# A change to a kernel

A Trainium2 kernel in Tile for eight cores. Each change is traced through the code before it is run; then its result is given, and at the end why.

## The inputs

From the reference program:

~~~python
kernel_name = 'mk_adj_resnorm_d1_adj_r2_f5d0a5'
_drawn_inputs = setup_float32
def setup_float32(seed: int=0):
    np.random.seed(seed)
    _w = jnp.asarray
    def _rec_inputs():
        import jax
        import jax.numpy as jnp
        _gk = jax.random.key(0)
        x = 7.22e-05 + 1 * jax.random.normal(jax.random.fold_in(_gk, 1), (8, 2048, 128), jnp.float32)
        _a = jax.random.bernoulli(jax.random.fold_in(_gk, 2), 0.00195312, (2048, 2048))
        _a = jnp.logical_or(_a, jnp.swapaxes(_a, -1, -2))
        _a = jnp.logical_or(_a, jnp.eye(2048, dtype=bool))
        _af = _a.astype(jnp.float32)
        _af = _af * jax.random.uniform(jax.random.fold_in(_gk, 3), (2048, 2048), jnp.float32, 0.05, 0.119748)
        adj = _af
        return (x, adj)
    x, adj = _rec_inputs()
    def _L0_gnn_setup():
        import jax, jax.numpy as jnp
        import numpy as np
        B, N, F_IN, F_OUT = (8, 2048, 128, 128)
        key = jax.random.key(0)
        k1, k2, k3 = jax.random.split(key, 3)
        H = jax.random.normal(k1, (B, N, F_IN), dtype=jnp.float32)
        W = jax.random.normal(k2, (F_IN, F_OUT), dtype=jnp.float32) * (1.0 / np.sqrt(F_IN))
        A = jax.random.normal(k3, (N, N), dtype=jnp.float32) * (1.414 * np.sqrt(2.0 / (N + N)))
        return {'H': H, 'W': W, 'A': A}
    _L0_gnn_all = _L0_gnn_setup()
    _L0_gnn_in = {k: v for k, v in _L0_gnn_all.items() if k in ('W',)}
    del _L0_gnn_all
    return {'x': x, 'adj': adj, 'L0_gnn_W': _L0_gnn_in['W']}
def setup_float32(seed=0):
    import zlib
    import numpy as np
    out = dict(_drawn_inputs(seed))
    spreads = {}
    factors = {}
    for name, (base, spread) in spreads.items():
        noise = np.random.default_rng([zlib.crc32(name.encode()), seed]).standard_normal(out[name].shape)
        drawn = base * np.exp(spread * noise) if base else spread * noise
        out[name] = jnp.asarray(drawn.astype(out[name].dtype))
    for name, factor in factors.items():
        out[name] = (out[name] * factor).astype(out[name].dtype)
    return out
def setup_inputs():
    return {k: jnp.asarray(v).astype(jnp.bfloat16) for k, v in setup_float32(0).items()}
~~~

## The kernel

This version passes the check below.

~~~python
from concourse import bass, mybir
from concourse.libnrt import (
    CoreAddress,
    get_dma_mask_from_physical,
    logical_to_physical_core_id,
)
from concourse.masks import make_identity
BF = mybir.dt.bfloat16
F32 = mybir.dt.float32
ACT = mybir.ActivationFunctionType
ALU = mybir.AluOpType
AX = mybir.AxisListType
ET = mybir.EngineType
P, K, NB, B, F, J = 128, 16, 256, 8, 128, 2
EPS = 1e-5
FMAX = 3.4028234663852886e38
PARTS = [[(0, 4)], [(4, 8), (8, 12), (12, 16)]]
KP = [(c[0][0], c[-1][1]) for c in PARTS]
XG = [[(0, 2), (2, 4), (4, 7)], [(0, 1), (1, 2), (2, 4), (4, 6), (6, 7)]]
ON_ACT = [[0, 1], [4, 5, 6, 8, 9, 10, 12, 13]]
def input_shard_spec():
    return {}
def kernel(tc, ins, outs):
    nc = tc.nc
    x, adj, w = ins["x"], ins["adj"], ins["L0_gnn_W"]
    out = outs[0]
    groups = [list(range(8))]
    sync_dep = mybir.DependencyInfo(mybir.DependencyClass.Sync, mybir.DependencyReason.DATA)
    nosync_dep = mybir.DependencyInfo(mybir.DependencyClass.NoSync, mybir.DependencyReason.DATA)
    with (
        tc.sbuf_pool(name="sb", bufs=1) as sb,
        tc.sbuf_pool(name="wk", bufs=3) as wk,
        tc.psum_pool(name="pz", bufs=1) as pz,
        tc.psum_pool(name="po", bufs=3) as po,
        tc.psum_pool(name="pd", bufs=1) as pd,
    ):
        dall = [sb.tile([P, 8, k1 - k0], F32, name=f"dall{i}") for i, (k0, k1) in enumerate(KP)]
        half = [[0, 1, 2, 3], [4, 5, 6, 7]]
        recv = [[sb.tile([P, 4, J * F], BF, name=f"recv{b}_{h}") for h in range(2)] for b in range(B)]
        with (
            tc.collective(
                replica_groups=groups,
                shared_outs=[d[:] for d in dall] + [r[:] for rr in recv for r in rr],
                sems=3 + B,
            ) as cc,
            tc.manual_schedule(engines={ET.PE}),
        ):
            osem = cc.sems[2:]
            ones = sb.tile([P, NB], BF, name="ones")
            nc.vector.memset(ones[:], 1.0)
            nc.scalar.preload_act_table(ACT.Sqrt)
            def mrows(i):
                return slice(KP[i][0] * P, KP[i][1] * P)
            arow = [[sb.tile([P, (k1 - k0) * P], BF, name=f"arow{i}{j}") for j in range(J)] for i, (k0, k1) in enumerate(KP)]
            acol = [[sb.tile([P, k1 - k0, NB], BF, name=f"acol{k0}") for k0, k1 in ch] for ch in PARTS]
            xown = sb.tile([P, B, J * F], BF, name="xown")
            def load_rows(i, n0):
                for j in range(J):
                    nc.sync.dma_start(out=arow[i][j][:], in_=adj[n0 + j * P : n0 + j * P + P, mrows(i)])
            def load_cols(i, n0):
                kb, ke = KP[i]
                cols = adj[mrows(i), n0 : n0 + NB].rearrange("(p k) n -> p k n", k=ke - kb)
                return [
                    nc.sync.dma_start(out=t[:], in_=cols[:, k0 - kb : k1 - kb]) for (k0, k1), t in zip(PARTS[i], acol[i])
                ]
            xt = [[None] * B for _ in PARTS]
            def load_x(i, b0, b1):
                kb, ke = KP[i]
                t = sb.tile([P, b1 - b0, (ke - kb) * F], BF, name=f"x{i}_{b0}")
                for b in range(b0, b1):
                    xt[i][b] = t[:, b - b0].rearrange("p (k f) -> p k f", f=F)
                return nc.sync.dma_start(
                    out=t[:], in_=x[b0:b1, mrows(i), :].rearrange("b (p k) f -> p b (k f)", k=ke - kb)
                )
            for arm in tc.SwitchCoreId([ET.SP], n=512):
                n0 = (arm.logical % 8) * NB
                load_rows(0, n0)
                load_cols(0, n0)
            load_x(0, *XG[0][0])
            wt = sb.tile([P, F], BF, name="wt")
            late = []
            for arm in tc.SwitchCoreId([ET.SP], n=512):
                n0 = (arm.logical % 8) * NB
                load_rows(1, n0)
                late += load_cols(1, n0)
                late.append(
                    nc.sync.dma_start(
                        out=xown[:],
                        in_=x[:, n0 : n0 + NB, :].rearrange("b (q e) f -> q b (e f)", e=J),
                    )
                )
            nc.sync.dma_start(out=wt[:], in_=w[:, :])
            for b0, b1 in XG[0][1:]:
                load_x(0, b0, b1)
            load_x(1, *XG[1][0])
            later = [load_x(1, b0, b1) for b0, b1 in XG[1][1:]]
            xl = []
            for i in range(len(PARTS)):
                later.append(load_x(i, B - 1, B))
                xl.append(xt[i][B - 1])
            ident = sb.tile([P, P], BF, name="ident")
            make_identity(nc, ident[:])
            def warm(n):
                t = po.tile([P, 512], F32, name="warm", tag="o")
                for _ in range(n):
                    nc.tensor.matmul(
                        t[:, 0:NB], lhsT=ones[:, 0:P], rhs=ones[:], start=True, stop=True, skip_group_check=True
                    )
            dps = pd.tile([P, 512], F32, name="dps")
            zz = [pz.tile([P, 2, NB], F32, name=f"zz{i}") for i in range(4)]
            S, G = [None] * K, [None] * K
            dpart = [sb.tile([P, k1 - k0], F32, name=f"dpart{i}") for i, (k0, k1) in enumerate(KP)]
            def transposes(i):
                kb, ke = KP[i]
                tp = [po.tile([P, 4, NB], BF, name=f"tp{k0}", tag="o") for k0, _ in PARTS[i]]
                for j in range(J):
                    for t, (k0, k1) in zip(tp, PARTS[i]):
                        for k in range(k0, k1):
                            nc.tensor.transpose(
                                t[:, k - k0, j * P : (j + 1) * P], arow[i][j][:, k - kb :: ke - kb], ident[:]
                            )
                return tp
            def symmetric(i, tp):
                kb, ke = KP[i]
                ends = []
                for (k0, k1), t, c in zip(PARTS[i], tp, acol[i]):
                    raw = wk.tile([P, k1 - k0, NB], BF, name="raw")
                    s = sb.tile([P, k1 - k0, NB], BF, name=f"S{k0}")
                    for a in range(0, k1 - k0, 2):
                        add = nc.vector.tensor_tensor(
                            out=raw[:, a : a + 2], in0=t[:, a : a + 2], in1=c[:, a : a + 2], op=ALU.add
                        )
                    for k in range(k0, k1):
                        S[k] = s[:, k - k0]
                        acc = dpart[i][:, k - kb : k - kb + 1]
                        if k in ON_ACT[i]:
                            nc.scalar.activation(out=S[k], in_=raw[:, k - k0], func=ACT.Relu, accum_out=acc)
                        else:
                            last = nc.vector.tensor_scalar(
                                out=S[k], in0=raw[:, k - k0], scalar1=0.0, scalar2=None, op0=ALU.max, op1=ALU.add,
                                accum_out=acc,
                            )
                inc = cc.remote_dma_broadcast_einops(
                    dall[i][:], dpart[i][:], remote_sem=cc.sems[i], repeat="R p f -> S p R f"
                )
                cc.wait_inc(cc.sems[i], inc, acquire=[dall[i][:]])
                return add, last
            def own_sums(i):
                for k in range(*KP[i]):
                    nc.tensor.matmul(
                        dps[:, 0:NB], lhsT=ones[:, 0:P], rhs=S[k], start=k == 0, stop=k == K - 1, skip_group_check=True
                    )
            def scale(i):
                kb, ke = KP[i]
                n = ke - kb
                dg = sb.tile([P, n], F32, name=f"dg{i}")
                nc.vector.tensor_reduce(out=dg[:], in_=dall[i][:].rearrange("p r k -> p k r"), axis=AX.X, op=ALU.add)
                nc.vector.scalar_tensor_tensor(
                    out=dg[:], in0=dg[:], scalar=0.0, in1=dg[:], op0=ALU.is_le, op1=ALU.add
                )
                dr = sb.tile([P, n], F32, name=f"dr{i}")
                nc.scalar.sqrt(dr[:], dg[:])
                dd = sb.tile([P, n], F32, name=f"dd{i}")
                nc.vector.reciprocal(dd[:], dr[:])
                for k in range(kb, ke):
                    G[k] = sb.tile([P, NB], BF, name=f"G{k}")
                    if k % 3 == 2:
                        nc.scalar.activation(out=G[k][:], in_=S[k], func=ACT.Copy, scale=dd[:, k - kb : k - kb + 1])
                    else:
                        nc.vector.tensor_scalar(
                            out=G[k][:], in0=S[k], scalar1=dd[:, k - kb : k - kb + 1], scalar2=None, op0=ALU.mult
                        )
            warm(14)
            tp = transposes(0)
            add0, _ = symmetric(0, tp)
            for ld in late:
                tc.add_manual_dep(ld.ins, add0.ins.name, sync_dep, reason="loads behind the exchange")
            own_sums(0)
            tp = transposes(1)
            scale(0)
            warm(4)
            _, last1 = symmetric(1, tp)
            for ld in later:
                tc.add_manual_dep(ld.ins, last1.ins.name, sync_dep, reason="loads behind the exchange")
            def gemm(i, b, ks=None):
                kb, ke = KP[i]
                z = zz[b % 4][:, b // 4]
                for k in ks or range(kb, ke):
                    nc.tensor.matmul(
                        z, lhsT=xt[i][b][:, k - kb], rhs=G[k][:], start=k == 0 and b < 4, stop=False,
                        skip_group_check=True,
                    )
            for b in range(B - 1):
                gemm(0, b)
            own_sums(1)
            scale(1)
            dn = sb.tile([P, J], F32, name="dn")
            junk = sb.tile([P, P], F32, name="junk")
            for e in range(J):
                dno = nc.vector.scalar_tensor_tensor(
                    out=junk[:], in0=dps[:, e:NB:2], scalar=1.0, in1=ident[:],
                    op0=ALU.mult, op1=ALU.mult, accum_out=dn[:, e : e + 1],
                )
                tc.add_manual_dep(dno.ins, last1.ins.name, nosync_dep, reason="after the exchange's own operand")
            nc.vector.scalar_tensor_tensor(
                out=dn[:], in0=dn[:], scalar=0.0, in1=dn[:], op0=ALU.is_le, op1=ALU.add
            )
            dns = sb.tile([P, J], F32, name="dns")
            nc.scalar.sqrt(dns[:], dn[:])
            epsd = sb.tile([P, J], F32, name="epsd")
            nc.vector.tensor_scalar(out=epsd[:], in0=dn[:], scalar1=EPS, scalar2=None, op0=ALU.mult)
            xs = sb.tile([P, B, J * F], BF, name="xs")
            xs32 = sb.tile([P, B, J * F], F32, name="xs32")
            for e in range(J):
                sl = slice(e * F, (e + 1) * F)
                nc.vector.tensor_scalar(
                    out=xs[:, :, sl], in0=xown[:, :, sl], scalar1=dns[:, e : e + 1], scalar2=-1.0,
                    op0=ALU.mult, op1=ALU.mult,
                )
            for b0, b1 in ((0, 2), (2, B)):
                for e in range(J):
                    sl = slice(e * F, (e + 1) * F)
                    nc.gpsimd.tensor_scalar(
                        out=xs32[:, b0:b1, sl], in0=xown[:, b0:b1, sl], scalar1=dns[:, e : e + 1], scalar2=1.0,
                        op0=ALU.mult, op1=ALU.mult,
                    )
            def ship(b, ob, parts):
                for arm in tc.SwitchCoreId([ET.Pool, ET.SP], n=512):
                    base = arm.logical - arm.logical % 8
                    rank = arm.logical % 8
                    phys0 = logical_to_physical_core_id(base, arm.node_id_4)
                    me = arm.pa.phys % 128
                    h = rank // 4
                    sem = osem[b + (h if b == B - 1 else 0)]
                    for o_ap, r_sl in parts:
                        cc.remote_dma(
                            recv[b][h][:, rank % 4, r_sl], o_ap, remote_sem=sem,
                            pid=CoreAddress.from_physical(phys0).pnc, routing_id=arm.pa.rid,
                            dma_engine_mask=get_dma_mask_from_physical(me, phys0),
                        )
                    if rank == 0:
                        counts = [0, 0]
                        for r_ in range(8):
                            src = logical_to_physical_core_id(base + r_, arm.node_id_4)
                            counts[r_ // 4] += len(parts) * bin(get_dma_mask_from_physical(src, me)).count("1")
                        dst = out[b].rearrange("(h r q e) o -> h q r (e o)", h=2, r=4, e=J)
                        if b == B - 1:
                            for hh in range(2):
                                cc.wait_inc(osem[b + hh], counts[hh], acquire=[recv[b][hh][:]])
                        else:
                            cc.wait_inc(osem[b], sum(counts), acquire=[r[:] for r in recv[b]])
                        for hh in range(2):
                            nc.sync.dma_start(out=dst[hh], in_=recv[b][hh][:])
            def rows(b, y, ycols, es, ob):
                ne = len(es)
                o = po.tile([P, 4, F], F32, name="o", tag="o")
                for i, c in enumerate(ycols):
                    nc.tensor.matmul(o[:, i], lhsT=y[:, c], rhs=wt[:], start=True, stop=True, skip_group_check=True)
                e0, e1 = es[0], es[-1] + 1
                u = wk.tile([P, J, F], F32, name="u")
                nc.vector.scalar_tensor_tensor(
                    out=u[:, 0:ne], in0=o[:, 0:ne], scalar=0.0,
                    in1=xs32[:, b, e0 * F : e1 * F].rearrange("p (e f) -> p e f", f=F),
                    op0=ALU.max, op1=ALU.add,
                )
                st = wk.tile([P, J, 6], F32, name="st")
                mv = wk.tile([P, J, 2], F32, name="mv")
                for i in range(ne):
                    nc.vector.bn_stats(out=st[:, i], in_=u[:, i])
                for i in range(ne):
                    nc.vector.bn_aggr(out=mv[:, i], in_=st[:, i])
                ve = wk.tile([P, J], F32, name="ve")
                nc.vector.tensor_tensor(out=ve[:, 0:ne], in0=mv[:, 0:ne, 1], in1=epsd[:, e0:e1], op=ALU.add)
                sd = wk.tile([P, J], F32, name="sd")
                nc.scalar.sqrt(sd[:, 0:ne], ve[:, 0:ne])
                rs = wk.tile([P, J], F32, name="rs")
                nc.vector.reciprocal(rs[:, 0:ne], sd[:, 0:ne])
                for i in range(ne):
                    nc.vector.tensor_scalar(
                        out=ob[:, i * F : (i + 1) * F], in0=u[:, i], scalar1=mv[:, i, 0:1],
                        scalar2=rs[:, i : i + 1], op0=ALU.subtract, op1=ALU.mult,
                    )
            def finish_batch(b):
                y = wk.tile([P, NB], BF, name="y")
                nc.scalar.mul(y[:], zz[b % 4][:, b // 4], -1.0)
                ob = sb.tile([P, J * F], BF, name=f"ob{b}")
                rows(b, y, [slice(e, NB, 2) for e in range(J)], [0, 1], ob)
                ship(b, ob, [(ob[:], slice(0, J * F))])
            kb, ke = KP[1]
            for b in range(B - 1):
                gemm(1, b, range(kb, kb + 5))
                if b:
                    finish_batch(b - 1)
                gemm(1, b, range(kb + 5, ke))
                for e in range(J):
                    nc.tensor.matmul(
                        zz[b % 4][:, b // 4, e::2], lhsT=xs[:, b, e * F : (e + 1) * F], rhs=ident[:],
                        start=False, stop=e == J - 1, skip_group_check=True,
                    )
            b = B - 1
            parts = []
            def half_gemm(z, e, k0, k1):
                for i, (kb, ke) in enumerate(KP):
                    for k in range(max(k0, kb), min(k1, ke)):
                        nc.tensor.matmul(
                            z, lhsT=xl[i][:, k - kb], rhs=G[k][:, e::2], start=False, stop=k == K - 1,
                            skip_group_check=True,
                        )
            def half_rows(z, e):
                y = wk.tile([P, P], BF, name="yl")
                nc.scalar.mul(y[:], z, -1.0)
                ob = sb.tile([P, F], BF, name=f"obl{e}")
                rows(b, y, [slice(0, P)], [e], ob)
                parts.append((ob[:], slice(e * F, (e + 1) * F)))
            zl = []
            for e in range(J):
                z = po.tile([P, 512], F32, name=f"zl{e}", tag="o")[:, 0:P]
                zl.append(z)
                nc.tensor.matmul(
                    z, lhsT=xs[:, b, e * F : (e + 1) * F], rhs=ident[:], start=True, stop=False,
                    skip_group_check=True,
                )
                half_gemm(z, e, 0, 8)
                if e == 0:
                    finish_batch(b - 1)
                else:
                    half_rows(zl[0], 0)
                half_gemm(z, e, 8, K)
            half_rows(zl[1], 1)
            ship(b, None, parts)
~~~

## The check

Each version is built for the chip and then run in the instruction-level simulator with its race detector on. The run must end, and the outputs must be finite and agree with the reference within bounds. A version can fail by a data race, a semaphore race, a deadlock, NaN or inf, wrong values, a read of memory that it has not written, or a refusal by the build. The simulator fills memory that was never written with NaN and refuses most reads of bytes that still belong to an earlier tile. Tile gives a tile its slot at its first write; tiles of one tag take their slots in the order in which the code first writes them, while other ready work may be reordered; a deadlock over slots is found when the kernel is built.

## Change 1, to the kernel above

~~~diff
--- before.py
+++ after.py
@@ -16,8 +16,8 @@
 FMAX = 3.4028234663852886e38
 PARTS = [[(0, 4)], [(4, 8), (8, 12), (12, 16)]]
 KP = [(c[0][0], c[-1][1]) for c in PARTS]
-XG = [[(0, 2), (2, 4), (4, 7)], [(0, 1), (1, 2), (2, 4), (4, 6), (6, 7)]]
-ON_ACT = [[0, 1], [4, 5, 6, 8, 9, 10, 12, 13]]
+XG = [[(0, 2), (2, 4), (4, 7), (7, 8)], [(0, 1), (1, 2), (2, 4), (4, 6), (6, 8)]]
+ON_ACT = [[0, 1], [4, 5, 8, 9, 12, 13]]
 def input_shard_spec():
     return {}
 def kernel(tc, ins, outs):
@@ -43,7 +43,7 @@
                 shared_outs=[d[:] for d in dall] + [r[:] for rr in recv for r in rr],
                 sems=3 + B,
             ) as cc,
-            tc.manual_schedule(engines={ET.PE}),
+            tc.manual_schedule(engines={ET.PE, ET.SP}),
         ):
             osem = cc.sems[2:]
             ones = sb.tile([P, NB], BF, name="ones")
@@ -64,40 +64,39 @@
                     nc.sync.dma_start(out=t[:], in_=cols[:, k0 - kb : k1 - kb]) for (k0, k1), t in zip(PARTS[i], acol[i])
                 ]
             xt = [[None] * B for _ in PARTS]
-            def load_x(i, b0, b1):
-                kb, ke = KP[i]
-                t = sb.tile([P, b1 - b0, (ke - kb) * F], BF, name=f"x{i}_{b0}")
-                for b in range(b0, b1):
-                    xt[i][b] = t[:, b - b0].rearrange("p (k f) -> p k f", f=F)
+            xg = [[], []]
+            for i, (kb, ke) in enumerate(KP):
+                for b0, b1 in XG[i]:
+                    t = sb.tile([P, b1 - b0, (ke - kb) * F], BF, name=f"x{i}_{b0}")
+                    xg[i].append((t, b0, b1))
+                    for b in range(b0, b1):
+                        xt[i][b] = t[:, b - b0].rearrange("p (k f) -> p k f", f=F)
+            def load_x(i, g):
+                kb, ke = KP[i]
+                t, b0, b1 = xg[i][g]
                 return nc.sync.dma_start(
                     out=t[:], in_=x[b0:b1, mrows(i), :].rearrange("b (p k) f -> p b (k f)", k=ke - kb)
                 )
+            wt = sb.tile([P, F], BF, name="wt")
+            behind0, behind1 = [], []
             for arm in tc.SwitchCoreId([ET.SP], n=512):
                 n0 = (arm.logical % 8) * NB
                 load_rows(0, n0)
                 load_cols(0, n0)
-            load_x(0, *XG[0][0])
-            wt = sb.tile([P, F], BF, name="wt")
-            late = []
-            for arm in tc.SwitchCoreId([ET.SP], n=512):
-                n0 = (arm.logical % 8) * NB
+                load_x(0, 0)
                 load_rows(1, n0)
-                late += load_cols(1, n0)
-                late.append(
-                    nc.sync.dma_start(
-                        out=xown[:],
-                        in_=x[:, n0 : n0 + NB, :].rearrange("b (q e) f -> q b (e f)", e=J),
-                    )
-                )
-            nc.sync.dma_start(out=wt[:], in_=w[:, :])
-            for b0, b1 in XG[0][1:]:
-                load_x(0, b0, b1)
-            load_x(1, *XG[1][0])
-            later = [load_x(1, b0, b1) for b0, b1 in XG[1][1:]]
-            xl = []
-            for i in range(len(PARTS)):
-                later.append(load_x(i, B - 1, B))
-                xl.append(xt[i][B - 1])
+                behind0 += load_cols(1, n0)[0:1]
+                load_x(0, 1)
+                load_x(0, 2)
+                nc.sync.dma_start(out=wt[:], in_=w[:, :])
+                behind1.append(load_x(1, 0))
+                nc.sync.dma_start(
+                    out=xown[:],
+                    in_=x[:, n0 : n0 + NB, :].rearrange("b (q e) f -> q b (e f)", e=J),
+                )
+            for g in range(1, len(XG[1])):
+                load_x(1, g)
+            load_x(0, len(XG[0]) - 1)
             ident = sb.tile([P, P], BF, name="ident")
             make_identity(nc, ident[:])
             def warm(n):
@@ -120,48 +119,47 @@
                                 t[:, k - k0, j * P : (j + 1) * P], arow[i][j][:, k - kb :: ke - kb], ident[:]
                             )
                 return tp
-            def symmetric(i, tp):
-                kb, ke = KP[i]
-                ends = []
-                for (k0, k1), t, c in zip(PARTS[i], tp, acol[i]):
-                    raw = wk.tile([P, k1 - k0, NB], BF, name="raw")
-                    s = sb.tile([P, k1 - k0, NB], BF, name=f"S{k0}")
-                    for a in range(0, k1 - k0, 2):
-                        add = nc.vector.tensor_tensor(
-                            out=raw[:, a : a + 2], in0=t[:, a : a + 2], in1=c[:, a : a + 2], op=ALU.add
+            def add_half(t, c, raw, a):
+                return nc.vector.tensor_tensor(
+                    out=raw[:, a : a + 2], in0=t[:, a : a + 2], in1=c[:, a : a + 2], op=ALU.add
+                )
+            def relu_sums(i, k0, k1, raw):
+                s = sb.tile([P, k1 - k0, NB], BF, name=f"S{k0}")
+                for k in range(k0, k1):
+                    S[k] = s[:, k - k0]
+                    acc = dpart[i][:, k - KP[i][0] : k - KP[i][0] + 1]
+                    if k in ON_ACT[i]:
+                        nc.scalar.activation(out=S[k], in_=raw[:, k - k0], func=ACT.Relu, accum_out=acc)
+                    else:
+                        nc.vector.tensor_scalar(
+                            out=S[k], in0=raw[:, k - k0], scalar1=0.0, scalar2=None, op0=ALU.max, op1=ALU.add,
+                            accum_out=acc,
                         )
-                    for k in range(k0, k1):
-                        S[k] = s[:, k - k0]
-                        acc = dpart[i][:, k - kb : k - kb + 1]
-                        if k in ON_ACT[i]:
-                            nc.scalar.activation(out=S[k], in_=raw[:, k - k0], func=ACT.Relu, accum_out=acc)
-                        else:
-                            last = nc.vector.tensor_scalar(
-                                out=S[k], in0=raw[:, k - k0], scalar1=0.0, scalar2=None, op0=ALU.max, op1=ALU.add,
-                                accum_out=acc,
-                            )
+            def new_raw():
+                return wk.tile([P, 4, NB], BF, name="raw")
+            def exchange(i):
                 inc = cc.remote_dma_broadcast_einops(
                     dall[i][:], dpart[i][:], remote_sem=cc.sems[i], repeat="R p f -> S p R f"
                 )
                 cc.wait_inc(cc.sems[i], inc, acquire=[dall[i][:]])
-                return add, last
-            def own_sums(i):
-                for k in range(*KP[i]):
+            def own_sums(k0, k1):
+                for k in range(k0, k1):
                     nc.tensor.matmul(
                         dps[:, 0:NB], lhsT=ones[:, 0:P], rhs=S[k], start=k == 0, stop=k == K - 1, skip_group_check=True
                     )
-            def scale(i):
-                kb, ke = KP[i]
-                n = ke - kb
-                dg = sb.tile([P, n], F32, name=f"dg{i}")
+            dgs = [sb.tile([P, ke - kb], F32, name=f"dg{i}") for i, (kb, ke) in enumerate(KP)]
+            dds = [sb.tile([P, ke - kb], F32, name=f"dd{i}") for i, (kb, ke) in enumerate(KP)]
+            def scale_root(i):
+                dg = dgs[i]
                 nc.vector.tensor_reduce(out=dg[:], in_=dall[i][:].rearrange("p r k -> p k r"), axis=AX.X, op=ALU.add)
                 nc.vector.scalar_tensor_tensor(
                     out=dg[:], in0=dg[:], scalar=0.0, in1=dg[:], op0=ALU.is_le, op1=ALU.add
                 )
-                dr = sb.tile([P, n], F32, name=f"dr{i}")
-                nc.scalar.sqrt(dr[:], dg[:])
-                dd = sb.tile([P, n], F32, name=f"dd{i}")
-                nc.vector.reciprocal(dd[:], dr[:])
+                nc.scalar.sqrt(dg[:], dg[:])
+            def scale(i):
+                kb, ke = KP[i]
+                dd = dds[i]
+                nc.vector.reciprocal(dd[:], dgs[i][:])
                 for k in range(kb, ke):
                     G[k] = sb.tile([P, NB], BF, name=f"G{k}")
                     if k % 3 == 2:
@@ -170,18 +168,6 @@
                         nc.vector.tensor_scalar(
                             out=G[k][:], in0=S[k], scalar1=dd[:, k - kb : k - kb + 1], scalar2=None, op0=ALU.mult
                         )
-            warm(14)
-            tp = transposes(0)
-            add0, _ = symmetric(0, tp)
-            for ld in late:
-                tc.add_manual_dep(ld.ins, add0.ins.name, sync_dep, reason="loads behind the exchange")
-            own_sums(0)
-            tp = transposes(1)
-            scale(0)
-            warm(4)
-            _, last1 = symmetric(1, tp)
-            for ld in later:
-                tc.add_manual_dep(ld.ins, last1.ins.name, sync_dep, reason="loads behind the exchange")
             def gemm(i, b, ks=None):
                 kb, ke = KP[i]
                 z = zz[b % 4][:, b // 4]
@@ -190,33 +176,62 @@
                         z, lhsT=xt[i][b][:, k - kb], rhs=G[k][:], start=k == 0 and b < 4, stop=False,
                         skip_group_check=True,
                     )
-            for b in range(B - 1):
-                gemm(0, b)
-            own_sums(1)
-            scale(1)
-            dn = sb.tile([P, J], F32, name="dn")
-            junk = sb.tile([P, P], F32, name="junk")
-            for e in range(J):
-                dno = nc.vector.scalar_tensor_tensor(
-                    out=junk[:], in0=dps[:, e:NB:2], scalar=1.0, in1=ident[:],
-                    op0=ALU.mult, op1=ALU.mult, accum_out=dn[:, e : e + 1],
-                )
-                tc.add_manual_dep(dno.ins, last1.ins.name, nosync_dep, reason="after the exchange's own operand")
-            nc.vector.scalar_tensor_tensor(
-                out=dn[:], in0=dn[:], scalar=0.0, in1=dn[:], op0=ALU.is_le, op1=ALU.add
-            )
-            dns = sb.tile([P, J], F32, name="dns")
-            nc.scalar.sqrt(dns[:], dn[:])
-            epsd = sb.tile([P, J], F32, name="epsd")
-            nc.vector.tensor_scalar(out=epsd[:], in0=dn[:], scalar1=EPS, scalar2=None, op0=ALU.mult)
-            xs = sb.tile([P, B, J * F], BF, name="xs")
+            with tc.manual_schedule(engines={ET.DVE, ET.Activation}):
+                warm(14)
+                tp0 = transposes(0)
+                raw = new_raw()
+                add_half(tp0[0], acol[0][0], raw, 0)
+                gate = add_half(tp0[0], acol[0][0], raw, 2)
+                for ld in behind0:
+                    tc.add_manual_dep(ld.ins, gate.ins.name, sync_dep, reason="loads behind the exchange")
+                relu_sums(0, 0, 4, raw)
+                exchange(0)
+                own_sums(0, 4)
+                tp1 = transposes(1)
+                scale_root(0)
+                raws = [new_raw() for _ in tp1]
+                add_half(tp1[0], acol[1][0], raws[0], 0)
+                scale(0)
+                for b in range(3):
+                    gemm(0, b)
+                add_half(tp1[0], acol[1][0], raws[0], 2)
+                relu_sums(1, 4, 8, raws[0])
+                add_half(tp1[1], acol[1][1], raws[1], 0)
+                add_half(tp1[1], acol[1][1], raws[1], 2)
+                relu_sums(1, 8, 12, raws[1])
+                gate = add_half(tp1[2], acol[1][2], raws[2], 0)
+                for ld in behind1:
+                    tc.add_manual_dep(ld.ins, gate.ins.name, sync_dep, reason="loads behind the exchange")
+                add_half(tp1[2], acol[1][2], raws[2], 2)
+                relu_sums(1, 12, 16, raws[2])
+                exchange(1)
+                own_sums(4, K)
+                for b in range(3, B - 1):
+                    gemm(0, b)
+                scale_root(1)
+                dn = sb.tile([P, J], F32, name="dn")
+                junk = sb.tile([P, P], F32, name="junk")
+                for e in range(J):
+                    nc.vector.scalar_tensor_tensor(
+                        out=junk[:], in0=dps[:, e:NB:2], scalar=1.0, in1=ident[:],
+                        op0=ALU.mult, op1=ALU.mult, accum_out=dn[:, e : e + 1],
+                    )
+                scale(1)
+                nc.vector.scalar_tensor_tensor(
+                    out=dn[:], in0=dn[:], scalar=0.0, in1=dn[:], op0=ALU.is_le, op1=ALU.add
+                )
+                dns = sb.tile([P, J], F32, name="dns")
+                nc.scalar.sqrt(dns[:], dn[:])
+                epsd = sb.tile([P, J], F32, name="epsd")
+                nc.vector.tensor_scalar(out=epsd[:], in0=dn[:], scalar1=EPS, scalar2=None, op0=ALU.mult)
+                xs = sb.tile([P, B, J * F], BF, name="xs")
+                for e in range(J):
+                    sl = slice(e * F, (e + 1) * F)
+                    nc.vector.tensor_scalar(
+                        out=xs[:, :, sl], in0=xown[:, :, sl], scalar1=dns[:, e : e + 1], scalar2=-1.0,
+                        op0=ALU.mult, op1=ALU.mult,
+                    )
             xs32 = sb.tile([P, B, J * F], F32, name="xs32")
-            for e in range(J):
-                sl = slice(e * F, (e + 1) * F)
-                nc.vector.tensor_scalar(
-                    out=xs[:, :, sl], in0=xown[:, :, sl], scalar1=dns[:, e : e + 1], scalar2=-1.0,
-                    op0=ALU.mult, op1=ALU.mult,
-                )
             for b0, b1 in ((0, 2), (2, B)):
                 for e in range(J):
                     sl = slice(e * F, (e + 1) * F)
@@ -303,7 +318,7 @@
                 for i, (kb, ke) in enumerate(KP):
                     for k in range(max(k0, kb), min(k1, ke)):
                         nc.tensor.matmul(
-                            z, lhsT=xl[i][:, k - kb], rhs=G[k][:, e::2], start=False, stop=k == K - 1,
+                            z, lhsT=xt[i][B - 1][:, k - kb], rhs=G[k][:, e::2], start=False, stop=k == K - 1,
                             skip_group_check=True,
                         )
             def half_rows(z, e):
~~~

### Trace

1. The diff, hunk by hunk.
   - `XG` gains (7, 8) in part 0 and ends (6, 8) in part 1; `ON_ACT[1]` loses 6 and 10.
   - The outer `manual_schedule` covers PE and SP.
   - The x tiles are made up front in `xg`, and `load_x` takes a group index. One `SwitchCoreId([ET.SP])` holds both row loads, both column loads, three x groups of part 0, `wt`, x group 0 of part 1 and `xown`. The rest follows it.
   - `symmetric` is split into `add_half`, `relu_sums`, `new_raw` and `exchange`; `scale` into `scale_root` and `scale`; `dr` is gone and `dg` is rooted in place.
   - The middle is reordered inside `manual_schedule(engines={ET.DVE, ET.Activation})`; `warm(4)` and the NoSync edges are gone, and the sync edges gate other loads.
   - `half_gemm` reads `xt[i][B - 1]`.

2. Is every x element loaded before a matmul reads it? Part 0 has groups 0 to 3: `load_x(0, 0)`, `load_x(0, 1)`, `load_x(0, 2)`, then `load_x(0, len(XG[0]) - 1)` = group 3, batch 7. Part 1 has groups 0 to 4: `load_x(1, 0)`, then `range(1, 5)`. All eight batches of both parts are written. `xt[i][7]` for part 1 is `t[:, 1]` of the tile `x1_6`, of shape [128, 2, 1536], rearranged to 12 by 128. `xt[1][7][:, k - 4]` for k = 4..15 stays inside. Total x bytes are those of the former groups plus the two single-batch tiles.

3. Does the gating on SP form a cycle? SP now issues in code order: rows 0, columns 0, x(0,0), rows 1, columns 1, x(0,1), x(0,2), `wt`, x(1,0), `xown`, then the rest. The first gate is `add_half(tp0[0], acol[0][0], raw, 2)`. It needs rows 0, columns 0 and `ident`, all issued ahead of the gated `load_cols(1, n0)[0:1]` or on other engines. Only the first of three column loads carries the edge; the other two sit behind it by SP issue order, and their own readers still wait on their data.

4. The second gate is `add_half(tp1[2], acol[1][2], raws[2], 0)`, and x(1,0) waits for it. It needs rows 1 and column load 3, both ahead of x(1,0). On DVE it stands behind `scale_root(0)`, hence behind exchange 0. That needs `dpart[0]` from every core, which rests on part 0 loads only. No x(1,g), `xown` or `wt` is needed before that gate, so the instruction-level graph is acyclic.

5. Gate and gated load share a switch: the one block holds the producers of gate 0 (rows 0, columns 0) and its dependents (columns 1). If a block were admitted only when all its outside waits were met, this would be a cycle. The former code had two blocks, and its gated `late` loads followed ungated row loads inside the second. The printed lines do not show how `SwitchCoreId` admits a block; it names only SP, so DVE, PE and ACT code is not inside it. At run time SP simply waits at the gated load while DVE proceeds. This remains the main open risk.

6. Where does `cc.wait_inc` for the exchanges execute? If it sat on SP in code order it would follow x(1,0), which needs exchange 0. The call names no engine, and the exchanges stand outside any switch. The deciding line is not printed.

7. DVE order against ACT. DVE: two adds, relu 2 and 3, reduce and fix of `dg0`, half add of `tp1[0]`, reciprocal, G0, G1, G3, second half, relu 6, 7, adds, relu 10, 11, adds, relu 14, 15. ACT: relu 0, 1, sqrt `dg0`, G2, relu 4, 5, 8, 9, 12, 13. The reciprocal waits for the sqrt, which waits only for earlier DVE work; G2 waits for the reciprocal. Relu 4 and 5 wait for the first half add of `tp1[0]`. Each cross wait points backward.

8. The tail of the block: `scale_root(1)` waits for exchange 1, whose `dpart[1]` columns 0..11 are all written by then. The `dn` reads of `dps` need `own_sums(4, K)`, which PE issues before `gemm(0, 3..6)` and which needs only S. Then DVE does reciprocal and G; ACT roots `dg1`, copies G5, G8, G11, G14, then roots `dn`. `xs` needs `xown`, issued behind gate 1, which is long past. No wait is circular.

9. PE order: warm, transposes 0, sums 0..3, transposes 1, `gemm(0, 0..2)`, sums 4..15, `gemm(0, 3..6)`. Tag "o" has three slots: warm takes one, `tp0` one, then `tp4`, `tp8`, `tp12`. The fourth and fifth first writes need warm and `tp0` released. Both `tp0` adds precede everything that needs `tp12`, so slots free in order. Banks: 4 for `zz`, 1 for `dps`, 3 for "o" = 8.

10. Accumulation bits. `dps` starts at k = 0 and ends at k = 15 alone in its bank. In `zz[b % 4]`, batch b < 4 issues `start` at k = 0 and batch b + 4 comes later in both loops: 0 precedes 4, 1 precedes 5, 2 precedes 6. The Trainium skill states that `first_mm` clears a whole bank's bits per quadrant and that a later matmul without it overwrites where the bit is clear. So batch 4's first write overwrites, and no clear follows it.

11. `raw` slots: four [128, 4, 256] bf16 tiles over three buffers. `raws[2]` is first written by gate 1, after relu 0..3 read the first `raw`; relu 2 and 3 stand ahead of it on DVE, and ACT reaches relu 0 and 1 first. No stall closes on itself.

12. In-place `nc.scalar.sqrt(dg[:], dg[:])` reads and writes the same fp32 elements, and the reciprocal reads `dgs[i]` afterwards through a tracked dependency. The removed NoSync edge on `dno` was order only; DVE code order now places it after exchange 1's operand. `G` covers k = 0..15, and `dpart` indices are `k - KP[i][0]`, 0..3 and 0..11.

13. Tail and shipping: `ship` puts its SP transfers after all loads in SP order. Every core issues its own loads without needing core 0's output, so SP on core 0 holding at an output wait starves no compute.

14. Weighing. Values, slots, bits and gating order all close from the printed lines. The riskiest new access is the gated `load_cols(1, n0)[0:1]` in the same switch as its gate's inputs; it closes because rows 0 and columns 0 are issued ahead of it on SP. A deadlock from block admission or from the engine of `wait_inc` is the remaining alternative. The forecast is that the version passes.

Verdict before the run: it passes the check (chance of passing: 62 in 100).

### Result

The version deadlocked.

~~~text
concourse.bass_interp.DeadlockException: Deadlock detected!
Core 0, ins I-154, BassTileSwitchBlock from kernel.py::82 deadlocked waiting for instruction I-7372, InstTensorTensor from kernel.py::123 to complete in instruction I-154
Core 0, ins I-154, BassTileSwitchBlock from kernel.py::82 deadlocked waiting for instruction I-7452, InstTensorTensor from kernel.py::123 to complete in instruction I-154
Core 0, ins I-7323, InstDMACopy from kernel.py::77 deadlocked waiting for instruction I-154, BassTileSwitchBlock from kernel.py::82 to start in instruction I-7323
Core 0, ins I-7324, InstDMACopy from kernel.py::77 deadlocked waiting for instruction I-7323, InstDMACopy from kernel.py::77 to start in instruction I-7324
Core 0, ins I-7325, InstDMACopy from kernel.py::77 deadlocked waiting for instruction I-7324, InstDMACopy from kernel.py::77 to start in instruction I-7325
Core 0, ins I-7362, InstMatmult from kernel.py::118 deadlocked waiting for instruction I-5755, InstDMACopy from kernel.py::59 to complete in instruction I-7362
Core 0, ins I-7362, InstMatmult from kernel.py::118 deadlocked waiting for instruction I-3389, InstDMACopy from kernel.py::59 to complete in instruction I-7362
Core 0, ins I-7362, InstMatmult from kernel.py::118 deadlocked waiting for instruction I-1023, InstDM
~~~

## Trying a fix

Step 5 found it: I-154, the switch block, waits to start until I-7372 and I-7452, both adds of `add_half`, complete; I-7362 is a matmult waiting for row loads I-5755, I-3389 and I-1023. The second gate's load shares that block, so both gated loads must leave it.

~~~diff
--- before.py
+++ after.py
@@ -86,9 +86,13 @@
                 load_x(0, 0)
                 load_rows(1, n0)
+            for arm in tc.SwitchCoreId([ET.SP], n=512):
+                n0 = (arm.logical % 8) * NB
                 behind0 += load_cols(1, n0)[0:1]
-                load_x(0, 1)
-                load_x(0, 2)
-                nc.sync.dma_start(out=wt[:], in_=w[:, :])
-                behind1.append(load_x(1, 0))
+            load_x(0, 1)
+            load_x(0, 2)
+            nc.sync.dma_start(out=wt[:], in_=w[:, :])
+            behind1.append(load_x(1, 0))
+            for arm in tc.SwitchCoreId([ET.SP], n=512):
+                n0 = (arm.logical % 8) * NB
                 nc.sync.dma_start(
                     out=xown[:],
~~~

The first block holds rows 0, columns 0, x(0,0) and rows 1 and has no gate. The second waits for gate 0, which needs only the first. The x(1,0) load stands outside and waits for gate 1, whose columns come from the second block; `xown` follows in a third. SP order and all bytes stay the same. The remaining risk is a fault hidden by the deadlock, such as an exchange instruction ordered on SP behind x(1,0). Chance of passing: 82 in 100.

The patched version passed the check.

The run confirms that the split lets the program end with right values; it was not run on a chip. The patch cures the fault and keeps both gates and the SP order. It gives up the single switch, and x(0,1), x(0,2), `wt` and x(1,0) leave the arms. Moving x(0,1), x(0,2) and `wt` out was not tested alone. Calling I-1023 a row load was a guess.

## Why change 1 failed

A switch block waits as one unit: a manual dependency on any instruction in an arm holds back every load in the block. The message bears this out, and it matches what Tile documents for `If` blocks. Before the change, the rows and columns of part 0 stood in a first switch, `late` in a second and `later` outside any switch, so no block fed the gate that it waited for.

On a chip. The build stops while the instructions are being ordered, so no program exists and nothing reaches a chip.

The trace in hindsight. Step 5 went wrong. It asked the right question, "If a block were admitted only when all its outside waits were met, this would be a cycle", then answered "At run time SP simply waits at the gated load while DVE proceeds" without support. Tile's documented treatment of `If` blocks as discrete units pointed the other way.

Steps 3 and 4 fell with it: "the instruction-level graph is acyclic" uses the wrong unit. Step 14's ground, "rows 0 and columns 0 are issued ahead of it on SP", orders instructions inside a block that never starts, and its claim that the gating order closes from the printed lines fails for the same reason. Step 8's "No wait is circular" holds only between single instructions, since `xown` sits in that block too.

Step 6 left open a wait that cannot hold SP in code order: `cc.wait_inc` by default executes nothing and holds no engine, and this core's later reads and writes of the `acquire=` buffers wait for the count. The patched version leaves those waits as they were and passes.

To carry over. When a change merges switch blocks or adds a manual dependency on an instruction inside an arm, redraw the graph with each block as one node. That graph must have no cycle, whether through one block or several; a block that holds both a producer of a gate outside it and a load that waits for that gate already closes one.
